# A change to a kernel

A Trainium2 kernel in raw Bass for eight cores. Each change is traced through the code before it is run; then its result is given, and at the end why.

## The inputs

From the reference program:

~~~python
kernel_name = 'mk_decoder_preln_d2_seqx_r4_fc1d6d'
~~~

The reference program's inputs, by name, type and shape, before any split over the cores:

~~~text
x: float32 [4, 512, 512]
ctx_1024: float32 [4, 512, 256]
L0_attn_weight_qkv: float32 [768, 512]
L0_attn_weight_proj: float32 [512, 512]
L0_xattn_Wq: float32 [128, 256]
L0_xattn_bq: float32 [128]
L0_xattn_Wk: float32 [128, 256]
L0_xattn_bk: float32 [128]
L0_ffn_w_gate: float32 [512, 2048]
L0_ffn_w_up: float32 [512, 2048]
L0_ffn_w_down: float32 [2048, 512]
L1_attn_Wq_down: float32 [384, 512]
L1_attn_q_ln_g: float32 [384]
L1_attn_q_ln_b: float32 [384]
L1_attn_Wq_up: float32 [3072, 384]
L1_attn_bq_up: float32 [3072]
L1_attn_Wkv_down: float32 [192, 512]
L1_attn_kv_ln_g: float32 [128]
L1_attn_kv_ln_b: float32 [128]
L1_attn_Wkv_up: float32 [4096, 128]
L1_attn_bkv_up: float32 [4096]
L1_attn_Wo: float32 [512, 2048]
L1_xattn_in_proj_w: float32 [512, 256]
L1_xattn_conv_w: float32 [512, 1, 4]
L1_xattn_conv_b: float32 [512]
L1_xattn_x_proj_w: float32 [48, 512]
L1_xattn_dt_proj_w: float32 [512, 16]
L1_xattn_dt_proj_b: float32 [512]
L1_xattn_A_log: float32 [512, 16]
L1_xattn_D: float32 [512]
L1_ffn_w1: float32 [1408, 512]
L1_ffn_w2: float32 [1408, 512]
L1_ffn_w3: float32 [512, 1408]
~~~

## The kernel

This version passes the check below. Parts that the changes do not touch are left out, as marked.

~~~python
from contextlib import ExitStack
import concourse.bass as bass
from concourse import mybir
F32 = mybir.dt.float32
F32R = mybir.dt.float32r
BF16 = mybir.dt.bfloat16
ALU = mybir.AluOpType
ACT = mybir.ActivationFunctionType
AX_X = mybir.AxisListType.X
NCORES = 8
P = 128
NB = 4
NT = 512
NP = NT // P
HALF = NT // 2
NOWN = HALF // P
D = 512
KD = D // P
# ... lines 19 to 26 left out
CT = DI // P
# ... lines 28 to 33 left out
H1, DN, DR, DV, QL, KVL = 16, 128, 64, 128, 384, 128
QK = QL + KVL + DR
KQ = QL // P
PAIRS = H1 // 2
# ... lines 38 to 40 left out
W1_CHUNKS = {"q": KQ, "kv": 1, "o": 2}
# ... lines 42 to 46 left out
NCHUNK, CH = 3 * CHUNKS, KD * FF1 // CHUNKS
# ... lines 48 to 56 left out
    def sb(name, shape, dt=F32):
        return ctx.enter_context(nc.sbuf_tensor(name, shape, dt))
# ... lines 59 to 65 left out
def mm3(pe, out, a, b, start=True, stop=True):
    pe.matmul(out, a[0], b[0], start=start, stop=False)
    pe.matmul(out, a[0], b[1], start=False, stop=False)
    return pe.matmul(out, a[1], b[0], start=False, stop=stop)
def lo_part(engine, out, full, hi):
    return engine.tensor_tensor(out, full, hi.bitcast(F32), ALU.subtract)
# ... lines 72 to 87 left out
        last = dve.bn_stats(f.stats[:, b, :], front_tile(g, b, p))
# ... lines 89 to 91 left out
        last = dve.bn_aggr(f.mv[:, b, :], f.stats[:, b, :])
# ... lines 93 to 98 left out
def stage_context(nc, g):
    with ExitStack() as ctx:
        sb, ps, sems = tensors(nc, ctx)
# ... lines 102 to 136 left out
        with nc.Block() as block:
            @block.sync
            def _(sp):
# ... lines 140 to 161 left out
            def _(act):
# ... lines 163 to 207 left out
            def _(pool):
# ... lines 209 to 217 left out
            def _(dve):
# ... lines 219 to 283 left out
            def _(pe):
# ... lines 285 to 302 left out
                for ct in range(CT):
                    pe.wait_ge(s["u_lo"], ct + 1)
                    done = mm3(pe, pa[2][0:48], xproj(ct), [us[:, h, ct] for h in range(2)], ct == 0, ct == CT - 1)
# ... lines 306 to 319 left out
def stage_front(nc, g):
    with ExitStack() as ctx:
        sb, ps, sems = tensors(nc, ctx)
# ... lines 323 to 333 left out
        kv = sb("att0_kv", [P, 2, NB, 2 * KV0 * DH0])
        att = sb("att0_att", [P, D])
        at = sb("att0_at", [P, 2, KD, P], F32R)
# ... lines 337 to 365 left out
        with nc.Block() as block:
            @block.sync
            def _(sp):
# ... lines 369 to 371 left out
                for q in range(NCHUNK):
                    weight, cols = chunk(q)
# ... lines 374 to 380 left out
            def _(act):
# ... lines 382 to 393 left out
                order = iter(range(NCHUNK))
# ... lines 395 to 479 left out
            def _(pool):
# ... lines 481 to 515 left out
            def _(dve):
# ... lines 517 to 555 left out
                def weighted(p):
                    dve.wait_ge(s["probs"], p + 1)
                    if p:
                        dve.wait_ge(s["att"], p)
                    for b in range(NB):
                        pr = probs[:, :, b:b + 1].rearrange("p (g r) o -> p g r o", g=KV0).to_broadcast([P, KV0, R0, DH0])
                        dve.tensor_tensor(heads(pv[:, b]), grouped(kv[:, p % 2, b, VO:]), pr, ALU.mult).then_inc(s["pv"], 1)
                def mlp_lo(t):
                    dve.wait_ge(fs["hi"], t + 1)
                    cols = slice(t * P, (t + 1) * P)
# ... lines 566 to 568 left out
                for p in range(NP + 3):
                    queries, end, cross, mlp = parts(p)
                    more = p + 1 < NP
# ... lines 572 to 603 left out
                        dve.tensor_tensor(g.X[:, p - 2], g.X[:, p - 2], op[:], ALU.add).then_inc(cs["x_add"], 1)
# ... lines 605 to 616 left out
                        dve.tensor_tensor(g.X[:, p - 1], g.X[:, p - 1], op[:], ALU.add).then_inc(s["x_add"], 1)
            @block.tensor
            def _(pe):
# ... lines 620 to 626 left out
                def turn1(n, t):
                    z = (cs, fs)[n]
                    bank = mlp_bank(t) if n else xp[1]
# ... lines 630 to 692 left out
def stage_ffn0(nc, g):
    with ExitStack() as ctx:
        sb, ps, sems = tensors(nc, ctx)
# ... lines 696 to 699 left out
        RING = 3
# ... lines 701 to 728 left out
        with nc.Block() as block:
            @block.sync
            def _(sp):
# ... lines 732 to 734 left out
                def load_chunk(q):
                    weight, cols = chunk(q)
# ... lines 737 to 739 left out
                def store_chunk(q):
                    weight, cols = chunk(q)
# ... lines 742 to 763 left out
            def _(pool):
# ... lines 765 to 770 left out
                    pool.tensor_tensor(dt, dt, g.soft_ln[:, ct], ALU.add).then_inc(s["sum"], 1)
# ... lines 772 to 790 left out
            def _(act):
# ... lines 792 to 802 left out
                def h_abs(v):
                    c, cols = unit(v)
# ... lines 805 to 808 left out
                def h_hi(v):
                    c, cols = unit(v)
# ... lines 811 to 841 left out
            def _(dve):
# ... lines 843 to 845 left out
                def compare(v):
                    _, cols = unit(v)
# ... lines 848 to 854 left out
                def rank_a(v):
                    _, cols = unit(v)
# ... lines 857 to 861 left out
                def rank_b(v):
                    _, cols = unit(v)
# ... lines 864 to 867 left out
                def select(v):
                    c, cols = unit(v)
# ... lines 870 to 874 left out
                def h_lo(v):
                    c, cols = unit(v)
# ... lines 877 to 936 left out
                    dve.tensor_tensor(g.X[:, t], g.X[:, t], op[t][:], ALU.add).then_inc(s["x_add"], 1)
# ... lines 938 to 945 left out
            def _(pe):
# ... lines 947 to 961 left out
                for c in range(C0):
                    x = lambda k: [xt[:, y, k] for y in range(2)]
                    for j in range(M):
# ... lines 965 to 969 left out
                        for which, bank in enumerate((gp, up)):
                            for k in range(KD):
                                at = (which * KD + k) * P
                                done = mm3(pe, bank[j % 2][:], [wgu[:, n % RING, y, at:at + P] for y in range(2)], x(k),
# ... lines 974 to 980 left out
def latent_down(nc, g, s):
    with ExitStack() as ctx:
        def sb(name, shape, dt=F32):
            return ctx.enter_context(nc.sbuf_tensor(name, shape, dt))
# ... lines 985 to 998 left out
        gb = sb("down_gb", [P, 2 * KQ + 2])
# ... lines 1000 to 1007 left out
        cols = lambda t: slice(t * P, (t + 1) * P)
# ... lines 1009 to 1012 left out
        with nc.Block() as block:
            @block.sync
            def _(sp):
# ... lines 1016 to 1023 left out
            def _(act):
# ... lines 1025 to 1051 left out
                def scale(c, half, out, done):
                    act.wait_ge(s["t_ps"], NCH * half + c + 1)
                    act.activation(out, turned_latent(c, half), ACT.Identity, bias=offset[c], scale=gain[c]).then_inc(done, 1)
                act.wait_ge(s["gb"], 1)
# ... lines 1056 to 1059 left out
                act.copy(g.kr[:], up[NCH][:]).then_inc(s["kr_hi"], 1)
                act.copy(g.kr_below[DR:], up[NCH][DR:]).then_inc(s["kr_hi"], 1)
                for c in range(KQ):
                    act.wait_ge(s["t_mul1"], c + 1)
                    act.copy(latent(c, 0, 1), scaled[:, 1, c]).then_inc(s["t_hi1"], 1)
# ... lines 1065 to 1068 left out
            def _(pool):
                for k in range(KD // 2, KD):
                    pool.wait_ge(s["w_hi"], k + 1)
                    lo_part(pool, wpart(1, k), wraw[:, k * QK:(k + 1) * QK], wpart(0, k)).then_inc(s["w_lo_b"], 1)
# ... lines 1073 to 1076 left out
                for c in range(NCH):
                    pool.wait_ge(s["t_mul0"], c + 1)
                    pool.wait_ge(s["t_hi0"], c + 1)
                    lo_part(pool, latent(c, 1, 0), scaled[:, 0, c], latent(c, 0, 0)).then_inc(s["t_lo"], 1)
                pair_lo(pool, g, "kv", 0, 0)
            @block.vector
            def _(dve):
                def x_lo(t):
                    dve.wait_ge(s["hi"], t + 1)
                    lo_part(dve, xt[:, 1, :, cols(t)], turned(t), xt[:, 0, :, cols(t)]).then_inc(s["lo"], 1)
                def key(t):
                    a, half = down[:, t, QL + KVL:], DR // 2
                    dve.tensor_tensor(kr[:, t, 0], a, table[:, 0, t], ALU.mult).then_inc(s["kr"], 1)
                    dve.tensor_tensor(kr2[:, t, 0:half], a[:, half:], table[:, 1, t, 0:half], ALU.mult).then_inc(s["kr"], 1)
                    dve.tensor_tensor(kr2[:, t, half:], a[:, 0:half], table[:, 1, t, half:], ALU.mult).then_inc(s["kr"], 1)
                    dve.wait_ge(s["kr"], 5 * t + 3)
                    dve.tensor_tensor(kr[:, t, 0], kr[:, t, 0], kr2[:, t], ALU.add).then_inc(s["kr"], 1)
                    dve.wait_ge(s["kr"], 5 * t + 4)
                    dve.tensor_copy(kr[:, t, 1], kr[:, t, 0]).then_inc(s["kr"], 1)
                for k in range(KD // 2):
                    dve.wait_ge(s["w_hi"], k + 1)
                    lo_part(dve, wpart(1, k), wraw[:, k * QK:(k + 1) * QK], wpart(0, k)).then_inc(s["w_lo_a"], 1)
                dve.wait_ge(s["load"], 32)
                dve.tensor_scalar(gb[:, 0:2 * KQ], gb[:, 0:2 * KQ], SCALE1, None, ALU.mult).then_inc(s["gb"], 1)
# ... lines 1101 to 1104 left out
                dve.tensor_scalar(g.bias[:, :, 0:3], g.bias[:, :, 0:3], SCALE1, None, ALU.mult).then_inc(g.s["consts"], 1)
                for t in range(NP):
# ... lines 1107 to 1117 left out
                    for n, part in enumerate(parts):
                        k = 2 * t + n
                        dve.tensor_scalar(part, part, mv[:, k, 0:1], rstd[:, k:k + 1], ALU.subtract, ALU.mult).then_inc(s["norm2"], 1)
                def multiply(c):
                    dve.wait_ge(s["t_ps"], NCH + c + 1)
                    dve.tensor_scalar(scaled[:, 1, c], turned_latent(c, 1), gain[c], offset[c], ALU.mult, ALU.add).then_inc(s["t_mul1"], 1)
                def low(c):
# ... lines 1125 to 1129 left out
                    lo_part(dve, latent(c, 1, 1), scaled[:, 1, c], latent(c, 0, 1)).then_inc(s["t_lo"], 1)
                dve.wait_ge(s["gb"], 1)
# ... lines 1132 to 1135 left out
                lo_part(dve, g.kr[below], up[NCH][below], g.kr[below]).then_inc(s["kr_lo"], 1)
# ... lines 1137 to 1143 left out
            def _(pe):
# ... lines 1145 to 1178 left out
def pair_load(sp, g, piece, r):
    at, size = W1_PIECES[piece]
    if r:
        sp.wait_ge(g.s[f"{piece}_lo"], W1_CHUNKS[piece] * r)
    sp.dma_start(g.raw[piece][:], g.dram["pair_w"][r, :, at:at + size]).then_inc(g.s[f"{piece}_load"], 16)
def pair_chunk(g, piece, r, h, k):
    at, size = W1_PIECES[piece]
    n = size // W1_CHUNKS[piece]
    return g.pair_w[:, r % 2, h, at + k * n:at + (k + 1) * n], g.raw[piece][:, k * n:(k + 1) * n]
def pair_hi(act, g, piece, r, k):
    out, raw = pair_chunk(g, piece, r, 0, k)
    act.wait_ge(g.s[f"{piece}_load"], 16 * (r + 1))
    act.copy(out, raw).then_inc(g.s[f"{piece}_hi"], 1)
def pair_lo(pool, g, piece, r, k):
    out, raw = pair_chunk(g, piece, r, 1, k)
    pool.wait_ge(g.s[f"{piece}_hi"], W1_CHUNKS[piece] * r + k + 1)
    lo_part(pool, out, raw, pair_chunk(g, piece, r, 0, k)[0]).then_inc(g.s[f"{piece}_lo"], 1)
def latent_heads(nc, g, s):
    with ExitStack() as ctx:
        def sb(name, shape, dt=F32):
            return ctx.enter_context(nc.sbuf_tensor(name, shape, dt))
        def ps(name, shape, dt=F32):
            return ctx.enter_context(nc.psum_tensor(name, shape, dt))
        U = 2
        rope, a_all = g.rope, g.a_all
        qn = sb("pair_qn", [P, 2, 2, NT], F32R)
        kn = sb("pair_kn", [P, 2, 2, NT], F32R)
        qr, swapped, rot = (sb(f"pair_{n}", [P, NT]) for n in ("qr", "qr_swapped", "rot"))
        qr_hi = sb("pair_qr_hi", [P, NT], F32R)
        qr1 = sb("pair_qr1", [P, 2, U, NT], F32R)
        qr2 = sb("pair_qr2", [P, 2, NT], F32R)
# ... lines 1210 to 1216 stand in the diff
        rows_b, rows_c = sb("scan_rows_b", [P, NROW, NT]), sb("scan_rows_c", [P, NROW, HALF])
        da = sb("scan_da", [P, 2, NT])
        st = sb("scan_state", [P, 3, NT])
        sc = [ps(f"pair_s{k}", [P, NT]) for k in range(2)]
        tb = [ps(f"pair_t{k}", [P, NT]) for k in range(2)]
        gb = [ps(f"pair_g{k}", [P, NT]) for k in range(2)]
        ob = [ps(f"pair_o{k}", [P, NT]) for k in range(2)]
# ... lines 1224 to 1250 stand in the diff
            return bias(r, {"qn": 0, "kn": 3}[kind] + u)
        def W(r, h, at, n):
            return g.pair_w[:, r % 2, h, at:at + n]
        with nc.Block() as block:
            @block.sync
            def _(sp):
                def load_rows(n):
# ... lines 1258 to 1261 left out
                    sp.dma_start(rows_c[:, n % NROW], g.bc_dram[NS + n:NS + n + 1, HALF:].to_broadcast([P, HALF])).then_inc(rows_load[n % NROW], 16)
                def rotary(r):
                    half = DR // 2
                    sp.wait_ge(s["qr_in"], r + 1)
                    if r:
                        sp.wait_ge(s["rot"], r)
                    for k in range(2 * U):
                        sp.dma_start(swapped[k * half:(k + 1) * half], qr[(k ^ 1) * half:((k ^ 1) + 1) * half]).then_inc(s["qr_swap"], 16)
                    sp.wait_ge(s["qr_hi"], r + 1)
                    if r >= 2:
                        sp.wait_ge(s["s_ps"], U * NP * (r - 1))
                    for u in range(U):
                        for k in range(2):
                            sp.dma_start(qr1[k * DR:(k + 1) * DR, r % 2, u].bitcast(F32),
                                         qr_hi[u * DR:(u + 1) * DR].bitcast(F32)).then_inc(s["qr_dup"], 16)
                load_rows(0)
                for piece in ("q", "kv"):
                    pair_load(sp, g, piece, 1)
                rotary(0)
# ... lines 1281 to 1292 left out
            def _(pool):
# ... lines 1294 to 1301 left out
                def gate_rstd(tok):
                    rstd_of(pool, g, s, tok + 1, g.gate_mv[:, tok, 1:2], g.gate_rstd[:, tok:tok + 1])
                for piece in ("q", "kv"):
                    for k in range(W1_CHUNKS[piece]):
                        pair_lo(pool, g, piece, 1, k)
                dbu(0)
                for m in range(NSTEP):
                    n, ct = m // CT, m % CT
                    r = m // (U * CT)
# ... lines 1311 to 1315 left out
                    own = st[:, m % 3, HALF:]
# ... lines 1317 to 1319 left out
                    pool.tensor_tensor(g.y[:, ct], g.y[:, ct], own, ALU.add).then_inc(s["y"], 1)
                    at = m % (U * CT)
                    if r + 2 < PAIRS and at in split_at:
                        pair_lo(pool, g, split_at[at][0], r + 2, split_at[at][1])
                    if at < W1_CHUNKS["o"]:
                        pair_lo(pool, g, "o", r, at)
# ... lines 1326 to 1328 left out
            def _(act):
                def rotary(r):
                    act.wait_ge(s["rot"], r + 1)
                    if r:
# ... lines 1333 to 1352 stand in the diff
                    act.activation(da[:, n % 2], g.dt[:, n % CT], ACT.Exp, scale=a_all[:, n % CT, n // CT:n // CT + 1]).then_inc(s["da"], 1)
                def exp(n, q):
                    act.wait_ge(s["nmax"], n + 1)
                    act.activation(pr_[:, q], sc[q % 2][:], ACT.Exp, bias=nmax[:, q:q + 1],
                                   accum_out=psum_[:, q:q + 1]).then_inc(s["exp"], 1)
# ... lines 1358 to 1375 stand in the diff
                    more_pairs = r + 1 < PAIRS
                    for u in range(U):
                        more = more_pairs or u < U - 1
                        for q in range(NP):
                            n = NP * (U * r + u) + q
                            act.wait_ge(s["t_ps2"], n + 1)
                            act.copy(pt[:, 0, :, q * P:(q + 1) * P], tb[q % 2][:].rearrange("p (k q) -> p k q", k=NP)).then_inc(s["pt_hi"], 1)
                            if u and more and q:
                                exp(n + NP - 1, q - 1)
                            if more:
                                decay(n)
                            if u == 0 and q:
                                if q >= 2:
# ... lines 1389 to 1401 stand in the diff
                                    act.wait_ge(s["w_ps"], NP * r)
                                pair_hi(act, g, "o", r + 1, at - (U * NP - W1_CHUNKS["o"]))
                        if more:
                            exp(NP * (U * r + u + 2) - 1, NP - 1)
                        else:
                            for n in range(CT * NS - CT, CT * NS):
                                decay(n)
# ... lines 1409 to 1419 stand in the diff
                def rotate_a(r):
                    dve.wait_ge(s["qr_in"], r + 1)
                    if r:
                        dve.wait_ge(s["qr_hi"], r)
                        dve.wait_ge(s["qr_lo"], r)
                    dve.tensor_tensor(rot[:], qr[:], rope[:, 0], ALU.mult).then_inc(s["rot1"], 1)
                def rotate_b(r):
# ... lines 1427 to 1429 left out
                    dve.wait_ge(s["rot2"], r + 1)
                    dve.tensor_tensor(rot[:], rot[:], swapped[:], ALU.add).then_inc(s["rot"], 1)
                def rotate_lo(r):
                    dve.wait_ge(s["qr_hi"], r + 1)
# ... lines 1434 to 1451 stand in the diff
                def normalise(n, u, q):
                    dve.wait_ge(s["exp"], n + 1)
                    dve.reciprocal(prec[:, q:q + 1], psum_[:, q:q + 1]).then_inc(s["prec"], 1)
                    if u == 0:
                        dve.wait_ge(s["prec"], n + 1)
                        dve.tensor_scalar(pr_[:, q], pr_[:, q], prec[:, q:q + 1], None, ALU.mult).then_inc(norm_sem[0], 1)
                def add(r, tok, out):
                    dve.wait_ge(s["w_ps"], NP * r + tok + 1)
                    if r:
                        dve.wait_ge(s["x_add"], NP * r)
                    dve.tensor_tensor(g.X[:, tok], g.X[:, tok], out[:], ALU.add).then_inc(s["x_add"], 1)
                def scan(n):
                    dve.wait_ge(s["da"], n + 1)
# ... lines 1465 to 1475 stand in the diff
                    if q:
                        normalise(q - 1, 0, q - 1)
                normalise(NP - 1, 0, NP - 1)
                for r in range(PAIRS):
                    more_pairs = r + 1 < PAIRS
                    for u in range(U):
                        more = more_pairs or u < U - 1
                        for q in range(NP):
                            n = NP * (U * r + u) + q
                            dve.wait_ge(s["pt_hi"], n + 1)
                            lo_part(dve, pt[:, 1, :, q * P:(q + 1) * P], tb[q % 2][:].rearrange("p (k q) -> p k q", k=NP),
# ... lines 1487 to 1517 stand in the diff
                    add(PAIRS - 1, tok, last_bank[tok])
                    dve.wait_ge(s["x_add"], NP * (PAIRS - 1) + tok + 1)
                    dve.bn_stats(g.gate_stats[:, tok, :], g.X[:, tok]).then_inc(s["stats"], 1)
                    dve.wait_ge(s["stats"], tok + 1)
# ... lines 1522 to 1543 stand in the diff
                        last = mm3(pe, out[:], [W(r, h, KVO + u * DN, DN) for h in range(2)], [g.ckv[:, h] for h in range(2)])
                    else:
                        at = {"qn": u, "qr": 2}[kind] * P
                        for k in range(KQ):
                            last = mm3(pe, out[:], [W(r, h, k * 3 * P + at, P) for h in range(2)],
                                       [g.cq[:, h, k] for h in range(2)], k == 0, k == KQ - 1)
# ... lines 1550 to 1556 stand in the diff
                    if n >= 2:
                        pe.wait_ge(s["exp"], n - 1)
                    cols = slice(q * P, (q + 1) * P)
                    mm3(pe, sc[q % 2][:], [qn[:, u, h, cols] for h in range(2)], [kn[:, u, h] for h in range(2)], True, False)
                    pe.matmul(sc[q % 2][:], qr1[:, r % 2, u, cols], g.kr[:], start=False, stop=False)
                    lanes = slice(u * DR, (u + 1) * DR)
                    pe.matmul(sc[q % 2][:], qr2[lanes, r % 2, cols], (g.kr_below if u else g.kr)[lanes], start=False,
                              stop=True).then_inc(s["s_ps"], 1)
                def project(r, tok, out, heads=range(U)):
                    if tok == 0:
                        pe.wait_ge(s["ot_lo"], U * r + heads[-1] + 1)
# ... lines 1568 to 1579 stand in the diff
                    more_pairs = r + 1 < PAIRS
                    for u in range(U):
                        for q in range(NP):
                            n = NP * (U * r + u) + q
                            pe.wait_ge(norm_sem[u], NP * r + q + 1)
                            if n >= 2:
                                pe.wait_ge(s["pt_lo"], n - 1)
                            for k in range(NP):
                                turned = pe.transpose(tb[q % 2][:, k * P:(k + 1) * P], pr_[:, q, k * P:(k + 1) * P], g.ident[:])
# ... lines 1589 to 1617 stand in the diff
    with ExitStack() as ctx:
        sb, ps, sems = tensors(nc, ctx)
        s1 = sems("down", "load norm xt hi lo w_hi w_lo_a w_lo_b d_ps d_in stats var eps rstd norm2 t_ps t_mul0 t_mul1 t_hi0 t_hi1 kv_mul1 kv_hi1 t_lo gb kr kr_ps kr_hi kr_lo")
        g.s = sems("pair", "c_load a_exp consts q_load q_hi q_lo kv_load kv_hi kv_lo o_load o_hi o_lo rows0 rows1 dbu da scan z y f_ps f_hi f_lo "
                           "qr_in qr_swap rot1 rot2 rot qr_hi qr_lo qr_dup s_ps nmax exp prec norm_dve norm_act t_ps2 pt_hi pt_lo o_ps ot_hi ot_lo w_ps x_add stats var eps rstd")
        g.raw = {piece: sb(f"pair_raw_{piece}", [P, size]) for piece, (_, size) in W1_PIECES.items()}
        g.pair_w = sb("pair_w", [P, 2, 2, WPAIR], F32R)
        g.bias = sb("pair_bias", [P, PAIRS, 7])
        g.rope = sb("pair_rope", [P, 2, NT])
        g.a_all = sb("scan_a_all", [P, CT, NS])
        g.cq = sb("latent_cq", [P, 2, KQ, NT], F32R)
# ... lines 1629 to 1633 left out
def stage_last(nc, g):
    with ExitStack() as ctx:
        sb, ps, sems = tensors(nc, ctx)
        gs = sems("gate", "norm silu gated t_ps x_add")
        s = sems("ffn1", "stats var eps rstd idb a_step xq t_ps t_in g_ps u_ps sg h hmax b_step hq1 hq ht_ps ht_in o_ps x_out")
        NTILE = NOWN
        wq = sb("wq", [P, 3, KD * FF1], BF16)
        gate = sb("gate_xn", [P, NP, HALF])
# ... lines 1642 to 1665 left out
        with nc.Block() as block:
            @block.sync
            def _(sp):
# ... lines 1669 to 1675 left out
            def _(act):
# ... lines 1677 to 1679 left out
                act.copy(idb[:], g.ident[:]).then_inc(s["idb"], 1)
                def x_in(t):
# ... lines 1682 to 1684 left out
                    act.copy(xt[:], tp[:, HB * P:(HB + KD) * P].rearrange("p (c t) -> p c t", c=KD)).then_inc(s["t_in"], 1)
# ... lines 1686 to 1691 left out
                def h_in(t, n, a, k):
                    act.wait_ge(s["ht_ps"], 2 * t + n + 1)
                    act.copy(ht[:, a:a + k], tp[:, 0:k * P].rearrange("p (c t) -> p c t", c=k)).then_inc(s["ht_in"], 1)
# ... lines 1695 to 1697 left out
                for t in range(NTILE):
                    if t + 1 < NTILE:
                        silu(t + 1)
                    if t:
                        act.wait_ge(s["o_ps"], t)
# ... lines 1703 to 1705 left out
            def _(pool):
# ... lines 1707 to 1709 left out
            def _(dve):
# ... lines 1711 to 1716 left out
                def x_add(t):
                    dve.wait_ge(gs["t_ps"], t + 1)
                    dve.tensor_tensor(X[:, t, :], X[:, t, :], turned_y[t][:], ALU.add).then_inc(gs["x_add"], 1)
                def x_stats(t):
                    dve.wait_ge(gs["x_add"], t + 1)
# ... lines 1722 to 1724 left out
                def x_quant(t):
# ... lines 1726 to 1729 left out
                    dve.tensor_scalar(xn[:], X[:, t, :], mv[:, t, 0:1], one(rstd), ALU.subtract, ALU.mult).then_inc(s["a_step"], 1)
# ... lines 1731 to 1738 left out
                    dve.tensor_scalar(xn[:], xn[:], one(xs), MAGIC, ALU.mult, ALU.add).then_inc(s["a_step"], 1)
# ... lines 1740 to 1742 left out
                    dve.tensor_scalar(xq[:], xn[:], MAGIC, 127.0, ALU.subtract, ALU.min).then_inc(s["xq"], 1)
# ... lines 1744 to 1747 left out
                def hidden(t):
# ... lines 1749 to 1766 left out
                    dve.tensor_scalar(h[:], h[:], hs[:], MAGIC, ALU.mult, ALU.add).then_inc(s["hq1"], 1)
# ... lines 1768 to 1770 left out
                    dve.tensor_scalar(hq[:], h[:], MAGIC, 127.0, ALU.subtract, ALU.min).then_inc(s["hq"], 1)
# ... lines 1772 to 1785 left out
            def _(pe):
# ... lines 1787 to 1845 left out
def decoder(nc, a):
    with ExitStack() as ctx:
        sb, ps, sems = tensors(nc, ctx)
# ... lines 1849 to 1866 left out
        with ExitStack() as scan:
            g.dt, g.u = (right(scan, n, [P, CT, NT]) for n in ("scan_dt", "scan_u"))
            down = ExitStack()
            _, _, sems = tensors(nc, down)
# ... lines 1871 to 1876 left out
            with ExitStack() as early:
                _, _, sems = tensors(nc, early)
# ... lines 1879 to 1882 left out
                with ExitStack() as front:
# ... lines 1884 to 1889 left out
                    _, _, sems = tensors(nc, front)
# ... lines 1891 to 1900 left out
def layouts(v, core):
    import numpy as np
    batch, half = core // 2, core % 2
# ... lines 1904 to 1910 left out
    order = [batch] + [b for b in range(NB) if b != batch]
# ... lines 1912 to 1965 left out
def kernel(**inputs):
# ... lines 1967 to 1977 left out
    for core in range(NCORES):
        batch, half = core // 2, core % 2
        out[batch, half * HALF:(half + 1) * HALF] = np.roll(r.results[core]["out_dram"], half * HALF, 1)
    return out
~~~

## The check

Each version is built for the chip and then run in the instruction-level simulator with its race detector on. The run must end, and the outputs must be finite and agree with the reference within bounds. A version can fail by a data race, a semaphore race, a deadlock, NaN or inf, wrong values, a read of memory that it has not written, or a refusal by the build. The simulator fills memory that was never written with NaN and refuses most reads of bytes that still belong to an earlier tile. The race detector takes semaphore waits and drains, with what follows from them, as order. Queue order serves between TensorE's matmuls and transposes, except in the row-tile case below; on another engine it does not order a compute instruction's write after an earlier compute instruction's read, whatever the distance. It also counts as data races, when nothing orders them, two engines on one PSUM bank and 32-partition quadrant, reads included; two matmuls from different row tiles of one tiling mode into one bank and quadrant; and two Pool instructions in which different Q7 cores both read or both write the same 16 partitions, the cores being counted from each operand's start partition. A wait on an engine's compute instruction covers its earlier compute instructions. Most reads of SBUF or PSUM bytes last written under another tensor's name are refused, padding included.

## Change 1, to the kernel above

~~~diff
--- before.py
+++ after.py
@@ -1210,7 +1210,7 @@
         v = sb("pair_v", [P, 2, NP, 2 * DV], F32R)
         pr_ = sb("pair_probs", [P, NP, NT])
         pt = sb("pair_pt", [P, 2, NP, NT], F32R)
-        ot = sb("pair_ot", [P, 2, 2, NT], F32R)
+        ot = sb("pair_ot", [P, 3, 2, NT], F32R)
         nmax, psum_, prec = (sb(f"pair_{n}", [P, NP]) for n in ("nmax", "psum", "prec"))
         loaded = sb("silu_loaded", [P, 1])
         NROW = 2
@@ -1224,27 +1224,36 @@
         KVO, OO = W1_PIECES["kv"][0], W1_PIECES["o"][0]
         rows_load = (s["rows0"], s["rows1"])
         DUP, SWAP = 16 * 2 * U, 16 * 2 * U
-        split_at = {0: ("kv", 0), 1: ("q", 0), 3: ("q", 1), 4: ("q", 2)}
-        out_bank = (1, 1, 0, 1)
+        split_at = {1: ("q", 0), 2: ("kv", 0), 3: ("q", 1), 4: ("q", 2)}
+        project_at = {1: 0, 2: 1, 4: 2, 5: 3}
+        add_at = {2: 0, 3: 1, 5: 2, 6: 3}
+        out_bank = (1, 0, 1, 0)
         last_bank = gb + sc
-        FILLS = [("qr", 0, 0), ("kn", 0, 0), ("qn", 0, 0), ("kn", 1, 0), ("qn", 1, 0), ("v", 0, 0), ("v", 0, 1)]
-        NF = len(FILLS)
-        HI = [kind != "qr" for kind, _, _ in FILLS]
-        NHI = sum(HI)
-        QN = [FILLS.index(("qn", u, 0)) for u in range(U)]
-        def side(u, q):
-            order = {1: 3, 3: 4} if u else {0: 0, 2: 1, 3: 2}
-            return [order[q]] if q in order else []
-        def behind(u):
-            return [5, 6] if u else []
+        def fills_of(r, at):
+            more = r + 1 < PAIRS
+            if at == 0:
+                return [("v", 0, r), ("v", 1, r)]
+            if at == 1 and r == 0:
+                return [("qr", 0, 1)]
+            if at in (2, 3, 5, 6) and more:
+                return [(("kn", "qn")[at in (3, 6)], at // NP, r + 1)]
+            if at == 7 and r + 2 < PAIRS:
+                return [("qr", 0, r + 2)]
+            return []
+        FIRST = [("qr", 0, 0), ("kn", 0, 0), ("qn", 0, 0), ("kn", 1, 0), ("qn", 1, 0)]
+        FILLS = FIRST + [f for r in range(PAIRS) for at in range(U * NP) for f in fills_of(r, at)]
+        SPLIT = [f for f in FILLS if f[0] != "qr"]
+        place = {f: n for n, f in enumerate(FILLS)}
+        split_place = {f: n for n, f in enumerate(SPLIT)}
+        slot = lambda r, u: 2 if u else r % 2
         norm_sem = (s["norm_dve"], s["norm_act"])
-        def target(kind, u, x):
+        def target(kind, u):
             if kind == "v":
-                return v[:, :, 2 * x:2 * x + 2, :]
+                return v[:, :, 2 * u:2 * u + 2, :]
             return (qn if kind == "qn" else kn)[:, u]
-        def bank(r, f):
-            b = gb[(NF * r + f) % 2]
-            return b[:].rearrange("p (t d) -> p t d", t=2) if FILLS[f][0] == "v" else b[:]
+        def bank(f):
+            b = gb[place[f] % 2]
+            return b[:].rearrange("p (t d) -> p t d", t=2) if f[0] == "v" else b[:]
         def bias(r, c):
             return g.bias[:, r, c:c + 1]
         def bias_of(r, kind, u):
@@ -1333,20 +1342,23 @@
                         act.wait_ge(s["qr_dup"], DUP * r)
                         act.wait_ge(s["qr_lo"], r)
                     act.copy(qr_hi[:], rot[:]).then_inc(s["qr_hi"], 1)
-                def fill(r, f):
-                    kind, u, x = FILLS[f]
-                    act.wait_ge(s["f_ps"], NF * r + f + 1)
+                def fill(f):
+                    kind, u, r = f
+                    act.wait_ge(s["f_ps"], place[f] + 1)
                     if kind == "qr":
                         if r:
                             act.wait_ge(s["qr_swap"], SWAP * r)
                             act.wait_ge(s["rot1"], r)
-                        act.activation(qr[:], bank(r, f), ACT.Identity, bias=bias(r, 2)).then_inc(s["qr_in"], 1)
+                        act.activation(qr[:], bank(f), ACT.Identity, bias=bias(r, 2)).then_inc(s["qr_in"], 1)
                         return
                     if kind == "v":
-                        last = act.copy(target(kind, u, x)[:, 0], bank(r, f))
+                        last = act.copy(target(kind, u)[:, 0], bank(f))
                     else:
-                        last = act.activation(target(kind, u, x)[:, 0], bank(r, f), ACT.Identity, bias=bias_of(r, kind, u))
+                        last = act.activation(target(kind, u)[:, 0], bank(f), ACT.Identity, bias=bias_of(r, kind, u))
                     last.then_inc(s["f_hi"], 1)
+                def output(r, u):
+                    act.wait_ge(s["o_ps"], U * r + u + 1)
+                    act.activation(ot[:, slot(r, u), 0], ob[0][:], ACT.Identity, bias=bias(r, 5 + u)).then_inc(s["ot_hi"], 1)
                 def decay(n):
                     if n >= 2:
                         act.wait_ge(s["scan"], n - 1)
@@ -1358,18 +1370,15 @@
                 def norm(r, u, q):
                     act.wait_ge(s["prec"], NP * (U * r + u) + q + 1)
                     act.activation(pr_[:, q], pr_[:, q], ACT.Copy, scale=prec[:, q:q + 1]).then_inc(norm_sem[1], 1)
-                for f in range(NF):
-                    fill(0, f)
-                    if f == 1:
+                for n, f in enumerate(FIRST):
+                    fill(f)
+                    if n == 1:
                         pair_hi(act, g, "o", 0, 1)
-                    if f == 3:
+                    if n == 3:
                         rotary(0)
-                    if f >= 3:
-                        k = f - 3
-                        if k < KQ:
-                            pair_hi(act, g, "q", 1, k)
-                        else:
-                            pair_hi(act, g, "kv", 1, 0)
+                for k in range(KQ):
+                    pair_hi(act, g, "q", 1, k)
+                pair_hi(act, g, "kv", 1, 0)
                 for q in range(NP):
                     exp(q, q)
                 for r in range(PAIRS):
@@ -1389,13 +1398,14 @@
                                     norm(r, 1, q - 2)
                                 exp(n + NP - 1, q - 1)
                             at = NP * u + q
-                            if more_pairs:
-                                if at == 2:
-                                    rotary(r + 1)
-                                for f in side(u, q):
-                                    fill(r + 1, f)
+                            if q == 0 and r + u:
+                                output(*divmod(U * r + u - 1, U))
+                            if more_pairs and at == 2:
+                                rotary(r + 1)
+                            for f in fills_of(r, at):
+                                fill(f)
                             if r + 2 < PAIRS and at in split_at:
-                                act.wait_ge(s["f_ps"], NF * (r + 1))
+                                act.wait_ge(s["f_ps"], place["v", 1, r] + 1)
                                 pair_hi(act, g, split_at[at][0], r + 2, split_at[at][1])
                             if more_pairs and at >= U * NP - W1_CHUNKS["o"]:
                                 if r:
@@ -1409,11 +1419,7 @@
                         if u == 0:
                             norm(r, 1, NP - 2)
                             norm(r, 1, NP - 1)
-                        act.wait_ge(s["o_ps"], U * r + u + 1)
-                        act.activation(ot[:, u, 0], ob[0][:], ACT.Identity, bias=bias(r, 5 + u)).then_inc(s["ot_hi"], 1)
-                        if more_pairs:
-                            for f in behind(u):
-                                fill(r + 1, f)
+                output(PAIRS - 1, U - 1)
                 act.activation(loaded[:], g.one[:], ACT.Silu)
             @block.vector
             def _(dve):
@@ -1434,18 +1440,22 @@
                     if r >= 2:
                         dve.wait_ge(s["s_ps"], U * NP * (r - 1))
                     lo_part(dve, qr2[:, r % 2], rot[:], qr_hi[:]).then_inc(s["qr_lo"], 1)
-                def fill(r, f):
-                    kind, u, x = FILLS[f]
+                def fill(f):
+                    kind, u, r = f
                     if kind == "qr":
                         return
-                    dve.wait_ge(s["f_hi"], NHI * r + sum(HI[:f]) + 1)
-                    out, hi = target(kind, u, x)[:, 1], target(kind, u, x)[:, 0]
+                    dve.wait_ge(s["f_hi"], split_place[f] + 1)
+                    out, hi = target(kind, u)[:, 1], target(kind, u)[:, 0]
                     if kind == "v":
-                        last = lo_part(dve, out, bank(r, f), hi)
+                        last = lo_part(dve, out, bank(f), hi)
                     else:
-                        last = dve.scalar_tensor_tensor(out=out, in0=bank(r, f), scalar=bias_of(r, kind, u), in1=hi.bitcast(F32),
+                        last = dve.scalar_tensor_tensor(out=out, in0=bank(f), scalar=bias_of(r, kind, u), in1=hi.bitcast(F32),
                                                         op0=ALU.add, op1=ALU.subtract)
                     last.then_inc(s["f_lo"], 1)
+                def output(r, u):
+                    dve.wait_ge(s["ot_hi"], U * r + u + 1)
+                    dve.scalar_tensor_tensor(out=ot[:, slot(r, u), 1], in0=ob[0][:], scalar=bias(r, 5 + u),
+                                             in1=ot[:, slot(r, u), 0].bitcast(F32), op0=ALU.add, op1=ALU.subtract).then_inc(s["ot_lo"], 1)
                 def maximum(n, q):
                     dve.wait_ge(s["s_ps"], n + 1)
                     dve.tensor_reduce(nmax[:, q:q + 1], sc[q % 2][:], AX_X, ALU.max, negate=True).then_inc(s["nmax"], 1)
@@ -1465,11 +1475,11 @@
                     dve.wait_ge(s["dbu"], n + 1)
                     dve.tensor_tensor_scan(st[:, n % 3], da[:, n % 2], st[:, n % 3], 0.0, ALU.mult, ALU.add).then_inc(s["scan"], 1)
                 rotate_a(0)
-                for f in range(NF):
-                    fill(0, f)
-                    if f == 3:
+                for n, f in enumerate(FIRST):
+                    fill(f)
+                    if n == 3:
                         rotate_b(0)
-                    if f == 4:
+                    if n == 4:
                         rotate_lo(0)
                 for q in range(NP):
                     maximum(q, q)
@@ -1487,31 +1497,30 @@
                                     pt[:, 0, :, q * P:(q + 1) * P]).then_inc(s["pt_lo"], 1)
                             if more:
                                 maximum(n + NP, q)
-                            if u == 0 and r:
-                                add(r - 1, q, ob[out_bank[q]])
+                            at = NP * u + q
+                            if r and at in add_at:
+                                tok = add_at[at]
+                                add(r - 1, tok, ob[out_bank[tok]])
                             if more:
                                 scan(n)
                             if more and q:
                                 normalise(n + NP - 1, (u + 1) % U, q - 1)
+                            if q == 0 and r + u:
+                                output(*divmod(U * r + u - 1, U))
                             if more_pairs:
-                                if u == 0 and q == 1:
+                                if at == 1:
                                     rotate_a(r + 1)
                                     rotate_b(r + 1)
-                                if u == 0 and q == 2:
+                                if at == 2:
                                     rotate_lo(r + 1)
-                                for f in side(u, q):
-                                    fill(r + 1, f)
+                            for f in fills_of(r, at):
+                                fill(f)
                         if more:
                             normalise(NP * (U * r + u + 2) - 1, (u + 1) % U, NP - 1)
                         else:
                             for n in range(CT * NS - CT, CT * NS - 2):
                                 scan(n)
-                        dve.wait_ge(s["ot_hi"], U * r + u + 1)
-                        dve.scalar_tensor_tensor(out=ot[:, u, 1], in0=ob[0][:], scalar=bias(r, 5 + u),
-                                                 in1=ot[:, u, 0].bitcast(F32), op0=ALU.add, op1=ALU.subtract).then_inc(s["ot_lo"], 1)
-                        if more_pairs:
-                            for f in behind(u):
-                                fill(r + 1, f)
+                output(PAIRS - 1, U - 1)
                 for tok in range(NP):
                     if tok in (0, 2):
                         scan(CT * NS - 2 + tok // 2)
@@ -1522,22 +1531,20 @@
                     dve.bn_aggr(g.gate_mv[:, tok, :], g.gate_stats[:, tok, :]).then_inc(s["var"], 1)
             @block.tensor
             def _(pe):
-                def fill(r, f):
-                    kind, u, x = FILLS[f]
-                    if f < 2:
-                        if r:
-                            pe.wait_ge(s["f_lo"], NHI * r - 1 + f)
-                    elif FILLS[f - 2][0] == "qr":
-                        pe.wait_ge(s["qr_in"], r + 1)
-                    else:
-                        pe.wait_ge(s["f_lo"], NHI * r + sum(HI[:f - 2]) + 1)
-                    if f in (0, 1):
-                        piece = "kv" if f else "q"
-                        pe.wait_ge(s[f"{piece}_lo"], W1_CHUNKS[piece] * (r + 1))
-                    out = gb[(NF * r + f) % 2]
+                def fill(f):
+                    kind, u, r = f
+                    if place[f] >= 2:
+                        before = FILLS[place[f] - 2]
+                        if before[0] == "qr":
+                            pe.wait_ge(s["qr_in"], before[2] + 1)
+                        else:
+                            pe.wait_ge(s["f_lo"], split_place[before] + 1)
+                    piece = "q" if kind[0] == "q" else "kv"
+                    pe.wait_ge(s[f"{piece}_lo"], W1_CHUNKS[piece] * (r + 1))
+                    out = gb[place[f] % 2]
                     if kind == "v":
                         for half in range(2):
-                            tok = (2 * x + half) * P
+                            tok = (2 * u + half) * P
                             last = mm3(pe, out[:, half * 2 * DV:(half + 1) * 2 * DV], [g.ckv[:, h, tok:tok + P] for h in range(2)],
                                        [W(r, h, KVO + 2 * DN, 2 * DV) for h in range(2)])
                     elif kind == "kn":
@@ -1550,7 +1557,7 @@
                     last.then_inc(s["f_ps"], 1)
                 def scores(r, u, q):
                     if q == 0:
-                        pe.wait_ge(s["f_lo"], NHI * r + sum(HI[:QN[u]]) + 1)
+                        pe.wait_ge(s["f_lo"], split_place["qn", u, r] + 1)
                         pe.wait_ge(s["qr_dup"], DUP * (r + 1))
                         pe.wait_ge(s["qr_lo"], r + 1)
                     n = NP * (U * r + u) + q
@@ -1568,12 +1575,27 @@
                         pe.wait_ge(s["o_lo"], W1_CHUNKS["o"] * (r + 1))
                     cols = slice(tok * P, (tok + 1) * P)
                     for u in heads:
-                        last = mm3(pe, out[:], [ot[:, u, h, cols] for h in range(2)],
+                        last = mm3(pe, out[:], [ot[:, slot(r, u), h, cols] for h in range(2)],
                                    [W(r, h, OO + u * D, D) for h in range(2)], u == 0, u == U - 1)
                     if heads[-1] == U - 1:
                         last.then_inc(s["w_ps"], 1)
-                for f in range(NF):
-                    fill(0, f)
+                def weighted(r, u, half):
+                    h0 = U * r + u
+                    pe.wait_ge(s["pt_lo"], NP * h0 + 2 * half + 2)
+                    if half == 0:
+                        pe.wait_ge(s["f_lo"], split_place["v", 1, r] + 1)
+                        if h0:
+                            pe.wait_ge(s["ot_lo"], h0)
+                        if r:
+                            pe.wait_ge(s["x_add"], NP * (r - 1) + (4 if u else 2))
+                    cols = slice(half * HALF, (half + 1) * HALF)
+                    for k in range(NP):
+                        done = mm3(pe, ob[0][:, cols], [v[:, h, k, u * DV:(u + 1) * DV] for h in range(2)],
+                                   [pt[:, h, k, cols] for h in range(2)], k == 0, k == NP - 1)
+                    if half:
+                        done.then_inc(s["o_ps"], 1)
+                for f in FIRST:
+                    fill(f)
                 for q in range(NP):
                     scores(0, 0, q)
                 for r in range(PAIRS):
@@ -1589,29 +1611,24 @@
                             turned.then_inc(s["t_ps2"], 1)
                             if more_pairs or u < U - 1:
                                 scores(r + (u + 1) // U, (u + 1) % U, q)
-                            if u == 0 and r:
-                                used = NP * (r - 1) + (0, 1, 0, 2)[q]
-                                if used:
-                                    pe.wait_ge(s["x_add"], used)
-                                project(r - 1, q, ob[out_bank[q]])
-                            if u and not more_pairs:
-                                project(r, q, last_bank[q], [0])
-                            if more_pairs:
-                                for f in side(u, q):
-                                    fill(r + 1, f)
-                        pe.wait_ge(s["pt_lo"], NP * (U * r + u) + NP)
-                        pe.wait_ge(s["f_lo"], NHI * (r + 1))
-                        if U * r + u:
-                            pe.wait_ge(s["ot_lo"], U * r + u)
-                        if u == 0 and r:
-                            pe.wait_ge(s["x_add"], NP * (r - 1) + 3)
-                        for k in range(NP):
-                            done = mm3(pe, ob[0][:], [v[:, h, k, u * DV:(u + 1) * DV] for h in range(2)],
-                                       [pt[:, h, k] for h in range(2)], k == 0, k == NP - 1)
-                        done.then_inc(s["o_ps"], 1)
-                        if more_pairs:
-                            for f in behind(u):
-                                fill(r + 1, f)
+                            at = NP * u + q
+                            if q == 0 and r + u:
+                                weighted(*divmod(U * r + u - 1, U), 1)
+                            for f in fills_of(r, at):
+                                fill(f)
+                            if r and at in project_at:
+                                tok = project_at[at]
+                                if tok >= 2:
+                                    pe.wait_ge(s["x_add"], NP * (r - 1) + tok - 1)
+                                if tok == 3:
+                                    pe.wait_ge(s["ot_lo"], U * r + 1)
+                                project(r - 1, tok, ob[out_bank[tok]])
+                            if q == NP - 1:
+                                weighted(r, u, 0)
+                            if u and q and not more_pairs:
+                                for tok in ((0,), (1, 2), (3,))[q - 1]:
+                                    project(r, tok, last_bank[tok], [0])
+                weighted(PAIRS - 1, U - 1, 1)
                 for tok in range(NP):
                     project(PAIRS - 1, tok, last_bank[tok], [U - 1])
 def stage_latent1(nc, g, down):
~~~

### Trace

**Step 1. The hunks in order.**
- `ot` goes from two slots to three: [P, 3, 2, NT], 4096 more bytes per partition.
- Tables: `split_at` reordered, `project_at`, `add_at`, `out_bank = (1, 0, 1, 0)`, a global `FILLS` list with `place`/`split_place`, `slot`; `target` and `bank` take new arguments.
- ACT: `fill(f)` with global counts; `output` as a function; prologue without the v fills; `output` moved to q == 0 of the next head; fills by `fills_of`; the split wait is `place["v", 1, r] + 1`.
- DVE: the same for `fill` and `output`; adds moved by `add_at`.
- PE: `fill` waits, `scores` wait, `project` slot, new `weighted` in two halves of `ob[0]`, projections at 1, 2, 4, 5, last-pair projections regrouped.

**Step 2. Space for `ot`.** The growth is 4 KiB. Many allocations live in left-out lines, so the total cannot be formed. A doubt remains here, without evidence of overflow.

**Step 3. Does the fill order agree on all three engines?** FIRST takes places 0–4. Pair 0 gives v0 5, v1 6, qr(1) 7, kn0(1) 8, qn0(1) 9, kn1(1) 10, qn1(1) 11, qr(2) 12. Pair 1 gives v0 13, v1 14, kn0(2) 15, and so on. PE, ACT and DVE all walk `fills_of(r, at)` in this order, so `f_ps` reaches `place[f] + 1`, and `f_hi`/`f_lo` reach `split_place[f] + 1`, exactly at the fill named. The last pair yields only v0 and v1.

Bank reuse: place 13 waits for qn1(1), place 11, by `f_lo`; place 14 waits for qr(2) by `qr_in` 3; place 7 waits for v0(0) by `f_lo`. ACT and then DVE read a split bank, and `f_lo` follows both. The qr bank has only ACT as reader. Closed by `before = FILLS[place[f] - 2]`.

**Step 4. Are fill targets overwritten early?** v is single. v0(r) is filled on PE at 0, after `weighted(r-1, 1, 1)` in the same turn; ACT writes v only after `f_ps` of that later matmul, which covers the earlier read. kn0/qn0(r+1) come at 2 and 3, while `scores(r, 0, ·)` were issued in pair r-1 at 4–7. kn1/qn1(r+1) come at 5 and 6, after `scores(r, 1, ·)` at 0–3. `scores` waits for `split_place["qn", u, r] + 1`, and kn of the same u precedes it. All are ordered.

**Step 5. Is qr overwritten while swapped?** qr(r+2) now fills at 7 of pair r, nearly a pair early. The ACT fill waits `SWAP * (r+2)` on `qr_swap` and r+2 on `rot1`, which cover both readers of qr(r+1): the swap DMAs and `rotate_a(r+1)` at 1. For r = 0, qr(1) fills at 1 and `rotate_a(1)` on DVE at 1 waits for it; PE issues that fill after only `f_lo` of v0, done by DVE at 0. There is no cycle in the printed lines; SP's loop is left out.

**Step 6. Weights.** ACT writes q and kv of r+2 into slot r % 2 after `f_ps` of v1(r). Every fill of pair r is at or before that place, so the readers are finished. qr(r+2) on PE at 7 waits `q_lo` at 3(r+3). Pool does q chunks at steps 1, 3, 4 and kv at 2, matching ACT's order. The tail `range(CT * NS - CT, CT * NS)` after 60 decays fits CT = 4, so eight pool steps make a pair, and Pool's step 4 needs no scan beyond the one at 4. The o weights of r+1 overwrite the slot of r-1 at 6 and 7, under the `w_ps` wait of `NP * r`; the last projection of r-1 is at 5.

**Step 7. Does the delayed second half race on pt?** `weighted(r, u, 0)` reads columns 0–255 at q == 3 after `pt_lo` 4·h0+2; half 1 reads 256–511 at the next q == 0 after 4·h0+4. ACT overwrites columns 0–127 after the next head's first transpose, issued after half 0; 128–255 likewise. Columns 256–383 are written after `t_ps2` of q == 2, which follows half 1 on PE. The Trainium skill's TensorE page says matmuls start and complete in program order, so that count covers half 1.

**Step 8. Do the halves destroy each other in `ob[0]`?** Half 1 has `start` at k == 0. The Trainium skill's PSUM page says that clears the bank's written bits, not its data. Half 0 is already complete and is not accumulated again, so its values stand. Between the halves PE issues only transposes and scores, in other banks; at 4 `weighted(r, 0, 1)` precedes the projection, and that goes to `ob[1]`.

**Step 9. Every writer of `ob[0]` and `ob[1]`, middle pair r = 3.**
- At 0: half 1 of head 5, then output raises `ot_lo` to 6.
- At 1: token 0 into `ob[1]`, waiting `ot_lo` 6; the old reader, add(1, 2), is covered by the `x_add` 8 wait in `weighted(2, 1, 0)`.
- At 2: token 1 into `ob[0]`, behind that same `ot_lo` wait.
- At 3: half 0 of head 6 waits `x_add` 10, meaning tokens 0 and 1 are added.
- At 4: half 1; then token 2 into `ob[1]` waits `x_add` 9.
- At 5: token 3 into `ob[0]` waits `x_add` 10 and `ot_lo` 7, so output(3, 0) is read out.
- At 7: half 0 of head 7 waits `x_add` 12.

Each bank change is covered, reads by ACT through `ot_hi` before `ot_lo` included.

**Step 10. Can those waits form a cycle?** At 3 PE waits for DVE's add of token 1 at 3; DVE needs the transposes and scores of 3, issued earlier in that PE turn, and token 1 from PE at 2. At 4 PE issues half 1, ACT copies, DVE finishes; at 5 PE waits for it. `x_add` 12 comes from DVE at 6, whose projection is PE at 5. ACT's norm of `u == 1` needs `prec` from DVE at an earlier turn. Every dependency points backward.

**Step 11. `ot` slots.** Slot r % 2 is written at 4 of pair r, read through 5 of pair r+1, and written again in pair r+2. Slot 2 is written at 0 of r+1, read at 1, 2, 4, 5, and rewritten at 0 of r+2 after `o_ps`. `project` and both `output`s use the same `slot(r, u)`. With the old two slots, output(r, 0) would have hit a live tile; the third removes that.

**Step 12. The last pair.** At 5 token 0 goes to `gb[0]` after `ot_lo` 15; both v fills were read out before `weighted(7, 0, 0)`. At 6 tokens 1 and 2 use `gb[1]` and `sc[0]`; at 7 token 3 uses `sc[1]`. PE at 6 has waited for norm(7, 1, 2), which ACT issues after the head's last `exp`, so the scores banks are free. No later start touches them before the `[U - 1]` part adds with start False. The final `weighted(7, 1, 1)` pairs with `output(PAIRS - 1, U - 1)`, and token 0 then waits `ot_lo` 16. DVE scans 60 and 61 before that output, which is what decay 63 needs.

**Step 13. Weighing.** No printed line yields a race, a cycle or a wrong operand. The riskiest new access is token 3 in `ob[0]` between two heads, closed by `pe.wait_ge(s["ot_lo"], U * r + 1)` with the `x_add` waits. The remaining doubts are 4 KiB of SBUF and SP's unseen order. The forecast is a pass.

Verdict before the run: it passes the check (chance of passing: 83 in 100).

### Result

The version passed the check. It also gave the right result on a Trainium2 chip.

## Why change 1 passed

A near version failed with a data race:

~~~text
RaceCondition: Single-core race (core 0)
WRITE(pair_ot) without proper synchronization with prior op READ(pair_ot) which is PE instruction #1579, but this WRITE is only synchronized with PE instructions through #1577.
Prior Instruction I-6545 :  PE Matmult out=[dt.float32@pair_o1_set:[[512, 128], [1, 512]]] in=[dt.float32r@pair_w_set+4352:[[10752, 128], [1, 512]], dt.float32r@pair_ot_set+256:[[2048, 128], [1, 128]]] start_tensor_calc=False stop_tensor_calc=False tile_size=(128, 128) tile_position=(0, 0) 
[cut]
~~~

From that version to this one:

~~~diff
--- before.py
+++ after.py
@@ -1211,5 +1211,5 @@
         pr_ = sb("pair_probs", [P, NP, NT])
         pt = sb("pair_pt", [P, 2, NP, NT], F32R)
-        ot = sb("pair_ot", [P, 2, 2, NT], F32R)
+        ot = sb("pair_ot", [P, 3, 2, NT], F32R)
         nmax, psum_, prec = (sb(f"pair_{n}", [P, NP]) for n in ("nmax", "psum", "prec"))
         loaded = sb("silu_loaded", [P, 1])
@@ -1246,4 +1246,5 @@
         place = {f: n for n, f in enumerate(FILLS)}
         split_place = {f: n for n, f in enumerate(SPLIT)}
+        slot = lambda r, u: 2 if u else r % 2
         norm_sem = (s["norm_dve"], s["norm_act"])
         def target(kind, u):
@@ -1358,5 +1359,5 @@
                 def output(r, u):
                     act.wait_ge(s["o_ps"], U * r + u + 1)
-                    act.activation(ot[:, u, 0], ob[0][:], ACT.Identity, bias=bias(r, 5 + u)).then_inc(s["ot_hi"], 1)
+                    act.activation(ot[:, slot(r, u), 0], ob[0][:], ACT.Identity, bias=bias(r, 5 + u)).then_inc(s["ot_hi"], 1)
                 def decay(n):
                     if n >= 2:
@@ -1454,6 +1455,6 @@
                 def output(r, u):
                     dve.wait_ge(s["ot_hi"], U * r + u + 1)
-                    dve.scalar_tensor_tensor(out=ot[:, u, 1], in0=ob[0][:], scalar=bias(r, 5 + u),
-                                             in1=ot[:, u, 0].bitcast(F32), op0=ALU.add, op1=ALU.subtract).then_inc(s["ot_lo"], 1)
+                    dve.scalar_tensor_tensor(out=ot[:, slot(r, u), 1], in0=ob[0][:], scalar=bias(r, 5 + u),
+                                             in1=ot[:, slot(r, u), 0].bitcast(F32), op0=ALU.add, op1=ALU.subtract).then_inc(s["ot_lo"], 1)
                 def maximum(n, q):
                     dve.wait_ge(s["s_ps"], n + 1)
@@ -1575,5 +1576,5 @@
                     cols = slice(tok * P, (tok + 1) * P)
                     for u in heads:
-                        last = mm3(pe, out[:], [ot[:, u, h, cols] for h in range(2)],
+                        last = mm3(pe, out[:], [ot[:, slot(r, u), h, cols] for h in range(2)],
                                    [W(r, h, OO + u * D, D) for h in range(2)], u == 0, u == U - 1)
                     if heads[-1] == U - 1:
~~~

It could most easily have broken where `output` now runs one turn into the next head. At turn 4 of pair r, ACT and DVE write `ot` of (r, 0), while PE still has tokens 2 and 3 of pair r-1 to project at turns 4 and 5, and those read (r-1, 0). ACT's `output` waits only for `o_ps` (DVE's for the `ot_hi` that follows), which `weighted(r, 0, 1)` raises before the token-2 projection is issued.

The near version put both in `ot[:, 0]`. Its message fits: `pair_ot_set+256` is slot 0, high part, token 2; `pair_o1` is `ob[1]`; `pair_w_set+4352` is 2688 + 1664, the low part of an even pair's output weight. So PE #1579 is the second matmul of that `mm3`, and #1577 is likely the `o_ps` matmul. The lines shown do not name the writer, but of the printed writes to `ot` only ACT's `output` writes the high part.

Here `slot = lambda r, u: 2 if u else r % 2` separates them. Slot r % 2 was last read by `project(r-2, 3)` at turn 5 of pair r-1, ahead of that `o_ps`. Slot 2 is rewritten only after the projections that read it, which end at turn 5 of the next pair. The rule is the checker's: a wait covers a PE instruction's predecessors, not its successors. The message shows it.

The trace in hindsight. Step 11 decided it, and named the fault of the two-slot form.

Four side claims are false.
- Step 5, "nearly a pair early": before the change `side` filled qr(r+2) at turn 0 of pair r+1, so turn 7 of pair r is one turn earlier.
- Step 5, "after only f_lo of v0": PE also waits `q_lo`, for qr(1) the value 6.
- Step 8, "only transposes and scores": in pair 7 at turn 7, `project(r, 3, last_bank[3], [0])` follows half 0, into `sc[1]`, harmlessly.
- Step 10, "at an earlier turn": `norm(r, 1, NP - 1)` needs the `normalise` after the same head's loop; ACT's `exp` comes first, so no cycle.

Step 6 inferred CT = 4 and Pool's needs, whose lines are left out; step 5 left SP's loop open. The pass shows that none of these hid a fault, and settles step 2's space doubt.

To carry over. When a buffer's writer is moved earlier relative to its readers on another engine, list the readers issued after the instruction whose count the writer waits for; each needs its own slot or a later wait.
